# A change to a kernel

A Trainium2 kernel in raw Bass. Each change is traced through the code before it is run; then its result is given, and at the end why.

## The inputs

From the reference program:

~~~python
kernel_name = 'mk_adj_resnorm_d1_adj_256_c655f7'
_drawn_inputs = setup_inputs
def setup_inputs(seed: int = 0):
    np.random.seed(seed)
    _w = jnp.asarray
    def _rec_inputs():
        import jax
        import jax.numpy as jnp
        _gk = jax.random.key(seed)
        x = -0.0005207 + 1.001 * jax.random.normal(jax.random.fold_in(_gk, 1), (8, 2048, 256), jnp.float32)
        _a = jax.random.bernoulli(jax.random.fold_in(_gk, 2), 0.015625, (8, 2048, 2048))
        _a = jnp.logical_or(_a, jnp.swapaxes(_a, -1, -2))
        _a = jnp.logical_or(_a, jnp.eye(2048, dtype=bool))
        adj = _a.astype(jnp.int32)
        return x, adj
    x, adj = _rec_inputs()
    def _L0_gnn_setup():
        import jax, jax.numpy as jnp
        import numpy as np
        NEG_INF = -1000000000.0
        LRELU_ALPHA = 0.2
        key = jax.random.key(seed)
        k1, k2, k3, k4, k5 = jax.random.split(key, 5)
        B, N, Din, H, F = (8, 1024, 256, 4, 64)
        X = jax.random.normal(k1, (B, N, Din), dtype=jnp.float32)
        A = jax.random.randint(k2, (B, N, N), 0, 2).astype(jnp.int32)
        W = jax.random.normal(k3, (Din, H * F), dtype=jnp.float32) * np.sqrt(2.0 / (Din + H * F))
        a_src = jax.random.normal(k4, (H, F), dtype=jnp.float32) * np.sqrt(2.0 / (1 + F))
        a_dst = jax.random.normal(k5, (H, F), dtype=jnp.float32) * np.sqrt(2.0 / (1 + F))
        return {'X': X, 'A': A, 'W': W, 'a_src': a_src, 'a_dst': a_dst}
    _L0_gnn_all = _L0_gnn_setup()
    _L0_gnn_in = {k: v for k, v in _L0_gnn_all.items() if k in ('W', 'a_src', 'a_dst', )}
    del _L0_gnn_all
    return {
        "x": x,
        "adj": adj,
        "L0_gnn_W": _L0_gnn_in["W"],
        "L0_gnn_a_src": _L0_gnn_in["a_src"],
        "L0_gnn_a_dst": _L0_gnn_in["a_dst"],
    }
def setup_inputs(seed=0):
    import zlib
    import numpy as np
    out = dict(_drawn_inputs(seed))
    spreads = {}
    factors = {}
    for name, (base, spread) in spreads.items():
        noise = np.random.default_rng([zlib.crc32(name.encode()), seed]).standard_normal(out[name].shape)
        drawn = base * np.exp(spread * noise) if base else spread * noise
        out[name] = jnp.asarray(drawn.astype(out[name].dtype))
    for name, factor in factors.items():
        out[name] = (out[name] * factor).astype(out[name].dtype)
    return out
~~~

## The kernel

This version passes the check below.

~~~python
import numpy as np
import concourse.bass as bass
from concourse import mybir
from contextlib import ExitStack
F32, F16, BF16 = mybir.dt.float32, mybir.dt.float16, mybir.dt.bfloat16
F8, I32, U8 = mybir.dt.float8e4, mybir.dt.int32, mybir.dt.uint8
ALU, ACT, AX = mybir.AluOpType, mybir.ActivationFunctionType, mybir.AxisListType
ON_SCALAR = (4, 3, 3, 3)
def gat_resnorm(nc, x, adj, w, a_src, a_dst, out):
    B, N, D = x.shape
    H, F = a_src.shape
    P = 128
    NK = N // (2 * P)
    NJ = 2 * NK
    HALF = N // 2
    NI = HALF // P
    C = F + 1
    UB = 2 * H
    NCH = NK // 2
    NP = NI // 2
    DC = D // P
    WC = D + 2 * H
    SLOPE = 0.2
    ONE = 8
    BIG = float(2.0 ** 100)
    VSCALE = float(2.0 ** 14)
    TINY = float(2.0 ** -80)
    ONES = ONE * 0x01010101
    x_pairs = x.rearrange("b (k p e) d -> b k p e d", p=P, e=2)
    out_pairs = out.rearrange("b (k p e) d -> b k p e d", p=P, e=2)
    adj_tiles = adj.rearrange("b (t p) j -> (b t) p j", p=P)
    s_rows = nc.dram_tensor("s_rows", (B, H, N), F32).ap()
    ctx = ExitStack()
    with ctx:
        def sb(name, shape, dt):
            return ctx.enter_context(nc.sbuf_tensor(name, shape, dt))
        def pb(name, shape, dt):
            return ctx.enter_context(nc.psum_tensor(name, shape, dt))
        def sem(name):
            return ctx.enter_context(nc.semaphore(name))
        pos = sb("pos", [P, 2, NK, 2 * HALF], U8)
        neg = sb("neg", [P, 2, NK, 2 * HALF], U8)
        sign = sb("sign", [P, 2, 2, 2 * HALF], U8)
        adjT = sb("adjT", [P, 2, NK, 2 * HALF], U8)
        adj_in = sb("adj_in", [P, 2, N // 2], I32)
        adj_code = sb("adj_code", [P, 2, N], U8)
        values = sb("values", [P, H, NJ, 2, 2 * C], F16)
        wh = sb("wh", [P, NJ, H, C], F32)
        sd = sb("sd", [P, 2 * H, NK, 2], F32)
        s_bc = sb("s_bc", [P, 2, HALF], F32)
        x_in = sb("x_in", [P, 2, 2, D], F32)
        xT = sb("xT", [P, 2, DC, P], F32)
        w_aug = sb("w_aug", [P, DC, WC], F32)
        sums = sb("sums", [P, 2, 2, 2, 2 * C], F32)
        part = sb("part", [P, 2, 2, C], F32)
        row = sb("row", [P, NI, C], F32)
        heads = sb("heads", [P, 2, NI, H * F], F32)
        resid = sb("resid", [P, 2, 2, D], F32)
        expo = sb("expo", [P, 2, D], F32)
        scaled = sb("scaled", [P, NK, C], F32)
        wh_sum = sb("wh_sum", [P, 2, H, F], F32)
        mean_w = sb("mean_w", [P, P], F32)
        id32 = sb("id32", [P, P], F32)
        id16 = sb("id16", [P, P], BF16)
        ones = sb("ones", [P, NJ * H], F32)
        neg_d = sb("neg_d", [P, H, NK, 2], F32)
        big_d = sb("big_d", [P, H, NK, 2], F32)
        shifted = sb("shifted", [P, H, NJ], F32)
        above = sb("above", [P, 3, H, NJ], F32)
        edge = sb("edge", [P, 2, H, NJ], F32)
        edge_n = sb("edge_n", [P, 2, H, NJ], F32)
        alpha_next = sb("alpha_next", [P, 2, H, NJ], F32)
        alpha = sb("alpha", [P, 2, H, NJ], F32)
        fold_next = sb("fold_next", [P, H, C], F32)
        fold = sb("fold", [P, H, C], F32)
        small = sb("small", [P, 64], F32)
        top, top_all = small[:, 0:H + 1], small[:, 5:5 + H + 1]
        w_top = small[:, 10:14]
        recip, recip_w = small[:, 14:14 + NI], small[:, 22:22 + NI]
        stats = small[:, 30:42].rearrange("p (t n) -> p t n", t=2)
        moments = small[:, 42:46].rearrange("p (t n) -> p t n", t=2)
        var_eps, rstd, minus_half = small[:, 46:48], small[:, 48:50], small[:, 50:52]
        sT = x_in[0:H * NK, 0, 0, :].rearrange("p (n e) -> p n e", e=2)
        a_bc = values[:, 0, :, :, :].rearrange("p a b c -> p (a b c)").bitcast(F32)[:, 0:2 * H * F]
        a_prod = values[:, 1, :, :, :].rearrange("p a b c -> p (a b c)").bitcast(F32)[:, 0:H * F]
        acc = pb("acc", [P, 4, 512], F32)
        adj_ps = pb("adj_ps", [P, NK, P], BF16)
        wh_ps = pb("wh_ps", [P, 2, 512], F32)
        x_ps = pb("x_ps", [P, 512], F32)
        xT_ps = x_ps[:, :].rearrange("p (e c n) -> p e c n", e=2, c=DC)
        sT_ps = wh_ps[0:H * NK, 0, 0:2 * P].rearrange("p (e n) -> p e n", e=2)
        waits_passed = sem("waits_passed")
        w_loaded = sem("w_loaded")
        x_loaded = [sem(f"x_loaded{i}") for i in range(2)]
        s_loaded = [sem(f"s_loaded{i}") for i in range(2)]
        resid_loaded = [sem(f"resid_loaded{i}") for i in range(2)]
        adj_loaded = [sem(f"adj_loaded{i}") for i in range(2)]
        s_stored = sem("s_stored")
        out_stored = [sem(f"out_stored{i}") for i in range(2)]
        consts_made = sem("consts_made")
        waug_made = sem("waug_made")
        adj_coded = sem("adj_coded")
        adj_turned = sem("adj_turned")
        adj_kept = sem("adj_kept")
        x_turned = sem("x_turned")
        x_kept = sem("x_kept")
        wh_made = sem("wh_made")
        wh_kept = sem("wh_kept")
        s_turned = sem("s_turned")
        s_kept = sem("s_kept")
        d_flipped = sem("d_flipped")
        big_made = sem("big_made")
        scalar_signs = sem("scalar_signs")
        vector_signs = sem("vector_signs")
        masks_made = sem("masks_made")
        sums_made = sem("sums_made")
        sums_kept = sem("sums_kept")
        sums_read = sem("sums_read")
        part_steps = sem("part_steps")
        recip_made = sem("recip_made")
        heads_made = sem("heads_made")
        values_scaled = sem("values_scaled")
        highs_made = sem("highs_made")
        values_made = sem("values_made")
        tops_made = sem("tops_made")
        tops_shared = sem("tops_shared")
        factor_steps = sem("factor_steps")
        exps_made = sem("exps_made")
        wh_added = sem("wh_added")
        mean_made = sem("mean_made")
        fold_made = sem("fold_made")
        latched = sem("latched")
        wtop_latched = sem("wtop_latched")
        elu_exp = sem("elu_exp")
        norm_steps = sem("norm_steps")
        rstd_made = sem("rstd_made")
        out_made = sem("out_made")
        NCONST = 9
        LEAD = 2
        NF = 9
        NS = 7
        NADD = NJ // 2 - 1
        def wait(eng, s, value):
            if not isinstance(value, int) or value > 0:
                eng.wait_ge(s, value)
        def apart(eng):
            eng.sem_inc(waits_passed, 1)
        def batches(eng, body):
            body(0, True, False)
            with eng.Fori(1, B - 1) as b:
                body(b, False, False)
            body(B - 1, False, True)
        X_START = NI * 2 + NI // 2
        X_STEPS = 3 * NI
        def x_step(q):
            return q * (X_STEPS - 4) // (NK - 1)
        def x_pairs_at(k, t, later):
            return [q for q in range(NK) if x_step(q) + later == NI * k + t - X_START]
        V_START = NCH * (UB - 2) + 2
        def value_step_at(b, k, c, first, last):
            if k < H:
                n = NCH * (UB + k) + c - V_START
                return None if first or n >= 4 * H else (b, n // 4, n % 4)
            n = NCH * k + c - V_START
            return None if last or n < 0 else (b + 1, n // 4, n % 4)
        block = ctx.enter_context(nc.Block())
        @block.sync
        def _(sp):
            def load_x(b, q):
                wait(sp, x_turned, NK * b + q - 1)
                apart(sp)
                if q == 0:
                    wait(sp, s_stored, 16 * b)
                apart(sp)
                sp.dma_start(x_in[:, q % 2, :, :], x_pairs[b, q, :, :, :]).then_inc(x_loaded[q % 2], 16)
            def load_s(b, k):
                u = UB * b + k
                if k == 0:
                    wait(sp, s_stored, 16 * (b + 1))
                    apart(sp)
                wait(sp, scalar_signs, NCH * (u - 1))
                apart(sp)
                wait(sp, vector_signs, (4 * NCH - sum(ON_SCALAR)) * (u - 1))
                apart(sp)
                half, h = k // H, k % H
                sp.dma_start(s_bc[:, k % 2, :],
                             s_rows[b, h:h + 1, half * HALF:(half + 1) * HALF].to_broadcast([P, HALF])
                             ).then_inc(s_loaded[k % 2], 16)
            def store_s(b):
                wait(sp, s_kept, b + 1)
                apart(sp)
                sp.dma_start(s_rows[b, :, :].rearrange("h (k n) -> (h k) n", k=NK),
                             x_in[0:H * NK, 0, 0, :]).then_inc(s_stored, 16)
            def load_resid(b, k):
                wait(sp, out_stored[k % 2], 8 * (UB * b + k - k % 2))
                apart(sp)
                sp.dma_start(resid[:, k % 2, :, :], x_pairs[b, k, :, :, :]).then_inc(resid_loaded[k % 2], 16)
            def store_out(b, k):
                r = UB * b + k
                wait(sp, out_made, 2 * (r + 1))
                apart(sp)
                sp.dma_start(out_pairs[b, k, :, :, :], resid[:, k % 2, :, :]).then_inc(out_stored[k % 2], 16)
            for c in range(DC):
                sp.dma_start(w_aug[:, c, 0:D], w[c * P:(c + 1) * P, :]).then_inc(w_loaded, 16)
            for i, a in enumerate((a_src, a_dst)):
                sp.dma_start(a_bc[:, i * H * F:(i + 1) * H * F],
                             a.rearrange("(o h) f -> o (h f)", o=1).to_broadcast([P, H * F])
                             ).then_inc(w_loaded, 16)
            def load_adj(n, i):
                wait(sp, adj_coded, 2 * (n - 1) + i + 1)
                apart(sp)
                sp.dma_start(adj_in[:, i, :], adj_tiles[n, :, i * (N // 2):(i + 1) * (N // 2)]
                             ).then_inc(adj_loaded[i], 16)
            for q in range(NK):
                load_x(0, q)
                load_adj(q, 0)
                load_adj(q, 1)
            for n in range(NI, NI + 4):
                load_adj(n, 0)
                load_adj(n, 1)
            store_s(0)
            load_s(0, 0)
            load_s(0, 1)
            load_adj(NI + 4, 0)
            load_adj(NI + 4, 1)
            def slot(b, k, first, last):
                if k < UB - 2:
                    load_s(b, k + 2)
                elif not last:
                    load_s(b + 1, k + 2 - UB)
                if not (first and k < 5):
                    store_out(b if k >= 5 else b - 1, (k - 5) % UB)
                if not (first and k < 3):
                    load_resid(b if k >= 3 else b - 1, (k - 3) % UB)
                for i in range(4):
                    n = 2 * NI * b + 2 * k + NI + 5 + i // 2
                    if not last or 2 * NI * (B - 1) + 2 * k + NI + 5 + i // 2 < 2 * NI * B:
                        load_adj(n, i % 2)
                    if not last and i % 2:
                        for q in {(1, 1): (0,), (1, 3): (1,), (2, 3): (2, 3), (3, 1): (4,),
                                  (3, 3): (5,), (4, 1): (6, 7)}.get((k, i), ()):
                            load_x(b + 1, q)
                if k == UB - 3 and not last:
                    store_s(b + 1)
            def body(b, first, last):
                for k in range(UB):
                    slot(b, k, first, last)
            batches(sp, body)
            for k in range(3, UB):
                store_out(B - 1, k)
                if k + 2 < UB and k >= 3:
                    load_resid(B - 1, k + 2)
            for i in range(2):
                sp.wait_ge(out_stored[i], 16 * UB * B // 2)
        @block.gpsimd
        def _(pool):
            def scale_values(b, h, i):
                g, t0 = i // 2, (i % 2) * NK
                step = 4 * (H * b + h) + i
                if i == 0:
                    wait(pool, factor_steps, NF * (b + 1))
                wait(pool, values_made, step)
                pool.tensor_tensor(scaled[:, :, :], wh[:, t0:t0 + NK, h, :],
                                   edge_n[:, g, h, t0:t0 + NK].unsqueeze(2).to_broadcast([P, NK, C]),
                                   ALU.mult).then_inc(values_scaled, 1)
            def low_values(b, h, i):
                g, t0 = i // 2, (i % 2) * NK
                step = 4 * (H * b + h) + i
                wait(pool, highs_made, step + 1)
                pool.tensor_tensor(values[:, h, t0:t0 + NK, g, C:2 * C], scaled[:, :, :],
                                   values[:, h, t0:t0 + NK, g, 0:C], ALU.subtract).then_inc(values_made, 1)
            def share_tops(b):
                wait(pool, tops_made, 2 * (b + 1))
                apart(pool)
                pool.partition_all_reduce(top_all[:, :], top[:, :], P, bass.bass_isa.ReduceOp.max
                                          ).then_inc(tops_shared, 1)
            def add_wh(b, adds):
                for i in adds:
                    a = wh[:, 0:2, :, 0:F] if i == 0 else wh_sum[:, :, :, :]
                    wait(pool, wh_kept, 2 * (NK * b + i + 2))
                    if i == 0:
                        wait(pool, mean_made, b)
                    wait(pool, wh_added, NADD * b + i)
                    pool.tensor_tensor(wh_sum[:, :, :, :], a, wh[:, 2 * i + 2:2 * i + 4, :, 0:F],
                                       ALU.add).then_inc(wh_added, 1)
            def latch(b):
                wait(pool, heads_made, UB * b)
                wait(pool, exps_made, 4 * (b + 1))
                wait(pool, fold_made, b + 1)
                wait(pool, part_steps, 3 * NP * UB * b)
                apart(pool)
                pool.tensor_scalar(alpha[:, :, :, :], alpha_next[:, :, :, :], 1.0, 0.0, ALU.mult, ALU.add
                                   ).then_inc(latched, 1)
                pool.tensor_scalar(fold[:, :, :], fold_next[:, :, :], 1.0, 0.0, ALU.mult, ALU.add
                                   ).then_inc(latched, 1)
                wait(pool, latched, 2 * (b + 1))
            def epilogue(b, k, c):
                half, h, i = k // H, k % H, c % 2
                m = NP * (UB * b + k) + c
                t0 = half * NI + 2 * c
                s = sums[:, i, :, :, :]
                wait(pool, sums_kept, m + 1)
                wait(pool, part_steps, 3 * m)
                pool.tensor_tensor(part[:, :, :, :], s[:, :, :, 0:C], s[:, :, :, C:2 * C], ALU.add
                                   ).then_inc(sums_read, 1)
                wait(pool, sums_read, m + 1)
                al = alpha[:, :, h, t0:t0 + 2].rearrange("p g t -> p t g").unsqueeze(3)
                pool.tensor_tensor(part[:, :, :, :], part[:, :, :, :], al.to_broadcast([P, 2, 2, C]),
                                   ALU.mult).then_inc(part_steps, 1)
                wait(pool, part_steps, 3 * m + 1)
                r = row[:, 2 * c:2 * c + 2, :]
                pool.tensor_tensor(r, part[:, :, 0, :], part[:, :, 1, :], ALU.add).then_inc(part_steps, 1)
                wait(pool, part_steps, 3 * m + 2)
                pool.tensor_tensor(r, r, fold[:, h, :].unsqueeze(1).to_broadcast([P, 2, C]), ALU.add
                                   ).then_inc(part_steps, 1)
            def finish_heads(b, k):
                half, h = k // H, k % H
                u = UB * b + k
                wait(pool, recip_made, 2 * (u + 1))
                wait(pool, out_made, 2 * (UB * b + half * H - H))
                pool.tensor_tensor(heads[:, half, :, h * F:(h + 1) * F], row[:, :, 0:F],
                                   recip_w[:, :].unsqueeze(2).to_broadcast([P, NI, F]), ALU.mult
                                   ).then_inc(heads_made, 1)
                wait(pool, heads_made, u + 1)
            def inv_std(b, k):
                r = UB * b + k
                wait(pool, norm_steps, NS * (r + 1))
                pool.tensor_tensor(rstd[:, :], var_eps[:, :], minus_half[:, :], ALU.pow).then_inc(rstd_made, 1)
            for ident in (id32, id16):
                pool.memset(ident[:, :], 0.0).then_inc(consts_made, 1)
            pool.memset(mean_w[:, :], TINY / N).then_inc(consts_made, 1)
            pool.memset(minus_half[:, :], -0.5).then_inc(consts_made, 1)
            pool.memset(ones[:, :], 1.0).then_inc(consts_made, 1)
            pool.memset(fold_next[:, :, :], TINY).then_inc(consts_made, 1)
            pool.memset(wh[:, :, :, F:C], 1.0).then_inc(consts_made, 1)
            pool.wait_ge(consts_made, NCONST - 2)
            for ident in (id32, id16):
                pool.affine_select(out=ident[:, :], in_=ident[:, :], compare_op=ALU.not_equal, fill=1.0, base=0,
                                   pattern=[[-1, P]], channel_multiplier=1).then_inc(consts_made, 1)
            add_wh(0, range(NADD))
            share_tops(0)
            for h in range(H):
                for i in range(4):
                    scale_values(0, h, i)
                    low_values(0, h, i)
            def slot(b, k, first, last):
                if not (first and k == 0):
                    finish_heads(b if k else b - 1, (k - 1) % UB)
                if k == 0:
                    latch(b)
                for c in range(NP):
                    v = value_step_at(b, k, c, first, last)
                    if v:
                        scale_values(*v)
                    if k == UB - 3 and c == 3 and not last:
                        share_tops(b + 1)
                    epilogue(b, k, c)
                    if v:
                        low_values(*v)
                    if not last:
                        adds = {(4, 0): (0, 1, 2), (5, 0): (3, 4), (5, 3): (5,), (6, 0): (6,)}.get((k, c), ())
                        add_wh(b + 1, adds)
                if not (first and k < 4):
                    inv_std(b if k >= 4 else b - 1, (k - 4) % UB)
            def body(b, first, last):
                for k in range(UB):
                    slot(b, k, first, last)
            batches(pool, body)
            finish_heads(B - 1, UB - 1)
            for k in range(4, UB):
                inv_std(B - 1, k)
        @block.scalar
        def _(act):
            def keep_xT(b, q):
                wait(act, x_turned, NK * b + q + 1)
                wait(act, wh_made, NK * b + q)
                act.activation(xT[:, :, :, :], xT_ps, ACT.Copy).then_inc(x_kept, 1)
            def keep_wh(b, q):
                wait(act, wh_made, NK * b + q + 1)
                if q == 0:
                    wait(act, values_made, 4 * H * b)
                    wait(act, wh_added, NADD * b)
                    wait(act, factor_steps, NF * b)
                    wait(act, d_flipped, b)
                    wait(act, s_turned, b)
                act.activation(wh[:, 2 * q:2 * q + 2, :, 0:F],
                               wh_ps[:, :, 0:D].rearrange("p e (h f) -> p e h f", h=H), ACT.Copy
                               ).then_inc(wh_kept, 1)
                act.activation(sd[:, :, q, :], wh_ps[:, :, D:WC].rearrange("p e c -> p c e"), ACT.Copy
                               ).then_inc(wh_kept, 1)
            def factor_exps(b):
                def f(n):
                    wait(act, factor_steps, NF * b + n)
                wait(act, latched, 2 * b)
                f(4)
                act.activation(edge[:, 0, :, :], shifted[:, :, :], ACT.Exp).then_inc(exps_made, 1)
                act.activation(edge[:, 1, :, :], shifted[:, :, :], ACT.Exp, scale=SLOPE).then_inc(exps_made, 1)
                f(7)
                act.activation(alpha_next[:, 0, :, :], above[:, 1, :, :], ACT.Exp, scale=1 - SLOPE
                               ).then_inc(exps_made, 1)
                act.activation(alpha_next[:, 1, :, :], above[:, 2, :, :], ACT.Exp, scale=SLOPE - 1
                               ).then_inc(exps_made, 1)
            def make_big(b):
                wait(act, wh_kept, 2 * NK * (b + 1))
                wait(act, scalar_signs, NCH * UB * b)
                act.activation(big_d[:, :, :, :], sd[:, H:2 * H, :, :], ACT.Copy, scale=BIG).then_inc(big_made, 1)
                wait(act, big_made, b + 1)
            def signs(b, k, c):
                h = k % H
                m = NCH * (UB * b + k) + c
                if c == 0:
                    wait(act, s_loaded[k % 2], 8 * (UB * b + k - k % 2) + 16)
                wait(act, masks_made, 2 * (m - 1))
                apart(act)
                for i in range(ON_SCALAR[c]):
                    kk, e = i // 2, i % 2
                    a = act.activation(sign[:, c % 2, kk, e:2 * HALF:2].bitcast(F8), s_bc[:, k % 2, :], ACT.Relu,
                                       bias=big_d[:, h, 2 * c + kk, e:e + 1], scale=BIG, saturate=False)
                a.then_inc(scalar_signs, 1)
            def keep_sums(b, k, c):
                m = NP * (UB * b + k) + c
                bank = (2 * c) % 4
                wait(act, sums_made, m + 1)
                wait(act, sums_read, m - 1)
                act.activation(sums[:, c % 2, :, :, :].rearrange("p t g n -> p t (g n)"),
                               acc[:, bank:bank + 2, 0:4 * C], ACT.Copy).then_inc(sums_kept, 1)
            def elu_part(b, k):
                half, c, r = k // H, k % H, UB * b + k
                wait(act, heads_made, UB * b + (half + 1) * H)
                wait(act, norm_steps, NS * (r - 1) + 2)
                act.activation(expo[:, :, :], heads[:, half, 2 * c:2 * c + 2, :], ACT.Exp).then_inc(elu_exp, 1)
            def high_values(b, h, i):
                g, t0 = i // 2, (i % 2) * NK
                step = 4 * (H * b + h) + i
                wait(act, values_scaled, step + 1)
                if i == 0:
                    wait(act, sums_made, NP * (UB * b - H + h + 1))
                act.activation(values[:, h, t0:t0 + NK, g, 0:C], scaled[:, :, :], ACT.Copy).then_inc(highs_made, 1)
            for q in range(NK):
                keep_xT(0, q)
                keep_wh(0, q)
            make_big(0)
            factor_exps(0)
            for h in range(H):
                for i in range(4):
                    high_values(0, h, i)
                signs(0, 0, h)
            for c in range(LEAD):
                signs(0, 1, c)
            def slot(b, k, first, last):
                for c in range(NCH):
                    ahead = k + 1 + (c + LEAD) // NCH
                    if ahead == UB and c + LEAD == NCH and not last:
                        make_big(b + 1)
                    if ahead < UB:
                        signs(b, ahead, (c + LEAD) % NCH)
                    elif not last:
                        signs(b + 1, ahead - UB, (c + LEAD) % NCH)
                    if not last:
                        for t in (2 * c, 2 * c + 1):
                            for q in x_pairs_at(k, t, 3):
                                keep_wh(b + 1, q)
                            for q in x_pairs_at(k, t, 1):
                                keep_xT(b + 1, q)
                    v = value_step_at(b, k, c, first, last)
                    if v:
                        high_values(*v)
                    keep_sums(b, k, c)
                    if c == 0 and k == UB - 2 and not last:
                        factor_exps(b + 1)
                    if c == 2 and not (first and k < 4):
                        elu_part(b if k >= 4 else b - 1, (k - 4) % UB)
            def body(b, first, last):
                for k in range(UB):
                    slot(b, k, first, last)
            batches(act, body)
            for k in range(4, UB):
                elu_part(B - 1, k)
        @block.vector
        def _(dve):
            def code_adj(n, i, half):
                wait(dve, adj_loaded[half], 16 * (n + 1))
                if half == 0:
                    wait(dve, adj_turned, n - 1)
                dve.tensor_scalar(adj_code[:, i, half * (N // 2):(half + 1) * (N // 2)], adj_in[:, half, :],
                                  0.0, float(ONE - 1), ALU.is_gt, ALU.add).then_inc(adj_coded, 1)
            def keep_adj(n, g, half, t):
                wait(dve, adj_turned, n + 1)
                wait(dve, masks_made, 2 * NCH * H * (g - 1))
                dve.tensor_copy(adjT[:, half, :, 2 * t * P:2 * (t + 1) * P].bitcast(I32),
                                adj_ps[:, :, :].bitcast(I32)).then_inc(adj_kept, 1)
            def keep_s(b):
                wait(dve, s_turned, b + 1)
                wait(dve, x_turned, NK * (b + 1))
                dve.tensor_copy(sT.rearrange("p n e -> p e n"), sT_ps).then_inc(s_kept, 1)
            def tops(b):
                wait(dve, wh_kept, 2 * NK * (b + 1))
                wait(dve, tops_shared, b)
                dve.tensor_reduce(top[:, 0:H], sd[:, H:2 * H, :, :], AX.XY, ALU.max).then_inc(tops_made, 1)
                dve.tensor_reduce(top[:, H:H + 1], wh[:, :, :, 0:F], AX.XYZ, ALU.max,
                                  apply_absolute_value=True).then_inc(tops_made, 1)
            def factors(b):
                n = [0]
                def step(ins):
                    n[0] += 1
                    ins.then_inc(factor_steps, 1)
                    wait(dve, factor_steps, NF * b + n[0])
                s = sd[:, 0:H, :, :].rearrange("p h k e -> p h (k e)")
                d = sd[:, H:2 * H, :, :].rearrange("p h k e -> p h (k e)")
                D_bc = top_all[:, 0:H].unsqueeze(2).to_broadcast([P, H, NJ])
                wait(dve, tops_shared, b + 1)
                wait(dve, wtop_latched, b)
                step(dve.tensor_scalar(w_top[:, 0:1], top_all[:, H:H + 1], 1e-30, None, ALU.max))
                step(dve.reciprocal(w_top[:, 1:2], w_top[:, 0:1]))
                step(dve.tensor_scalar(w_top[:, 2:3], w_top[:, 1:2], VSCALE, None, ALU.mult))
                step(dve.tensor_tensor(shifted[:, :, :], d, D_bc, ALU.subtract))
                step(dve.tensor_tensor(above[:, 0, :, :], s, D_bc, ALU.add))
                step(dve.tensor_scalar(above[:, 1, :, :], above[:, 0, :, :], 0.0, None, ALU.min))
                step(dve.tensor_scalar(above[:, 2, :, :], above[:, 0, :, :], 0.0, None, ALU.max))
            def factors_end(b):
                dve.tensor_scalar(wh[:, :, :, F], ones[:, :].rearrange("p (j h) -> p j h", h=H), w_top[:, 0:1], None,
                                  ALU.mult).then_inc(factor_steps, 1)
                wait(dve, exps_made, 4 * b + 2)
                wait(dve, values_made, 4 * H * b)
                dve.tensor_scalar(edge_n[:, :, :, :], edge[:, :, :, :], w_top[:, 2:3], None, ALU.mult
                                  ).then_inc(factor_steps, 1)
            def make_fold(b):
                wait(dve, mean_made, b + 1)
                wait(dve, latched, 2 * b)
                dve.tensor_scalar(fold_next[:, :, 0:F], wh_ps[:, 1, 0:H * F].rearrange("p (h f) -> p h f", h=H),
                                  w_top[:, 1:2], None, ALU.mult).then_inc(fold_made, 1)
            def flip_d(b):
                wait(dve, vector_signs, (4 * NCH - sum(ON_SCALAR)) * UB * b)
                dve.tensor_scalar(neg_d[:, :, :, :], sd[:, H:2 * H, :, :], -1.0, None, ALU.mult
                                  ).then_inc(d_flipped, 1)
                wait(dve, d_flipped, b + 1)
            def signs(b, k, c):
                h = k % H
                m = NCH * (UB * b + k) + c
                if c == 0:
                    wait(dve, s_loaded[k % 2], 8 * (UB * b + k - k % 2) + 16)
                for i in range(ON_SCALAR[c], 4):
                    kk, e = i // 2, i % 2
                    wait(dve, masks_made, 2 * (m - 1))
                    dve.tensor_scalar(sign[:, c % 2, kk, e:2 * HALF:2], s_bc[:, k % 2, :],
                                      neg_d[:, h, 2 * c + kk, e:e + 1], float(ONE), ALU.is_gt, ALU.mult
                                      ).then_inc(vector_signs, 1)
            def masks(b, k, c):
                half, u = k // H, UB * b + k
                m = NCH * u + c
                per_unit = 4 * NCH - sum(ON_SCALAR)
                if c == 0:
                    wait(dve, adj_kept, NI * (2 * b + half + 1))
                    wait(dve, sums_made, NP * (u - 1))
                wait(dve, scalar_signs, m + 1)
                wait(dve, vector_signs, per_unit * u + sum(4 - n for n in ON_SCALAR[0:c + 1]))
                def words(t):
                    return t.rearrange("p k n -> p (k n)").bitcast(I32)
                sg = words(sign[:, c % 2, :, :])
                ad = words(adjT[:, half, 2 * c:2 * c + 2, :])
                dve.tensor_tensor(words(pos[:, k % 2, 2 * c:2 * c + 2, :]), sg, ad, ALU.bitwise_and
                                  ).then_inc(masks_made, 1)
                dve.scalar_tensor_tensor(words(neg[:, k % 2, 2 * c:2 * c + 2, :]), sg, ONES, ad,
                                         ALU.bitwise_xor, ALU.bitwise_and).then_inc(masks_made, 1)
            def make_recip(b, k):
                u = UB * b + k
                wait(dve, part_steps, 3 * NP * (u + 1))
                wait(dve, heads_made, u)
                dve.reciprocal(recip[:, :], row[:, :, F]).then_inc(recip_made, 1)
                wait(dve, recip_made, 2 * u + 1)
                dve.tensor_scalar(recip_w[:, :], recip[:, :], w_top[:, 3:4], None, ALU.mult).then_inc(recip_made, 1)
            def latch_top(b):
                wait(dve, factor_steps, NF * b + 1)
                wait(dve, recip_made, 2 * UB * b)
                dve.tensor_copy(w_top[:, 3:4], w_top[:, 0:1]).then_inc(wtop_latched, 1)
                wait(dve, wtop_latched, b + 1)
            def norm_start(b, k):
                half, c, i, r = k // H, k % H, k % 2, UB * b + k
                n = [0]
                def step(ins):
                    n[0] += 1
                    ins.then_inc(norm_steps, 1)
                wait(dve, elu_exp, r + 1)
                wait(dve, resid_loaded[i], 8 * (UB * b + k - i) + 16)
                res = resid[:, i, :, :]
                step(dve.scalar_tensor_tensor(expo[:, :, :], expo[:, :, :], 1.0, res, ALU.min, ALU.add))
                wait(dve, norm_steps, NS * r + 1)
                step(dve.scalar_tensor_tensor(res, heads[:, half, 2 * c:2 * c + 2, :], 0.0, expo[:, :, :],
                                              ALU.max, ALU.add))
                wait(dve, norm_steps, NS * r + 2)
                for t in range(2):
                    step(dve.bn_stats(stats[:, t, :], resid[:, i, t, :]))
                wait(dve, norm_steps, NS * r + 4)
                apart(dve)
                for t in range(2):
                    step(dve.bn_aggr(moments[:, t, :], stats[:, t, :]))
                wait(dve, norm_steps, NS * r + 6)
                wait(dve, rstd_made, r)
                step(dve.tensor_scalar(var_eps[:, :], moments[:, :, 1], 1e-5, None, ALU.add))
            def norm_end(b, k):
                i, r = k % 2, UB * b + k
                wait(dve, rstd_made, r + 1)
                for t in range(2):
                    dve.tensor_scalar(resid[:, i, t, :], resid[:, i, t, :], moments[:, t, 0:1], rstd[:, t:t + 1],
                                      ALU.subtract, ALU.mult).then_inc(out_made, 1)
                wait(dve, out_made, 2 * (r + 1))
            dve.wait_ge(w_loaded, 16 * (DC + 2))
            done = 0
            for c in range(DC):
                for i in range(2):
                    wait(dve, waug_made, done)
                    dve.tensor_tensor(a_prod, w_aug[:, c, 0:D], a_bc[:, i * D:(i + 1) * D], ALU.mult
                                      ).then_inc(waug_made, 1)
                    dve.wait_ge(waug_made, done + 1)
                    dve.tensor_reduce(w_aug[:, c, D + i * H:D + (i + 1) * H],
                                      a_prod.rearrange("p (h f) -> p h f", h=H), AX.X, ALU.add
                                      ).then_inc(waug_made, 1)
                    done += 2
            for n in range(NI):
                code_adj(n, n % 2, 0)
                code_adj(n, n % 2, 1)
                if n:
                    keep_adj(n - 1, 0, 0, n - 1)
            keep_adj(NI - 1, 0, 0, NI - 1)
            for n in range(NI, NI + 2):
                code_adj(n, n % 2, 0)
                code_adj(n, n % 2, 1)
            for n in range(NI, NI + 2):
                keep_adj(n, 1, 1, n - NI)
                code_adj(n + 2, n % 2, 0)
                code_adj(n + 2, n % 2, 1)
            keep_s(0)
            tops(0)
            flip_d(0)
            factors(0)
            factors_end(0)
            make_fold(0)
            for c in range(NCH):
                signs(0, 0, c)
                masks(0, 0, c)
            def slot(b, k, first, last):
                more = not (last and k == UB - 1)
                nb, nk = (b, k + 1) if k < UB - 1 else (b + 1, 0)
                turn = not last or k < H - 1
                code = not last or k < H - 2
                n0 = 2 * NI * b + 2 * k + NI + 2
                g = 2 * nb + nk // H + 1
                half, t0 = (nk // H + 1) % 2, 2 * (nk % H)
                if k == UB - 1 and more:
                    flip_d(nb)
                for c in range(NCH):
                    if more:
                        signs(nb, nk, c)
                        masks(nb, nk, c)
                    if c == 0 and not (first and k == 0):
                        make_recip(b if k else b - 1, (k - 1) % UB)
                    if c == 0 and k == 0:
                        latch_top(b)
                    if c == 0 and not (first and k < 5):
                        norm_end(b if k >= 5 else b - 1, (k - 5) % UB)
                    if c == 1 and turn:
                        keep_adj(n0, g, half, t0)
                    if c == 3 and not (first and k < 4):
                        norm_start(b if k >= 4 else b - 1, (k - 4) % UB)
                    if c == 3 and turn:
                        keep_adj(n0 + 1, g, half, t0 + 1)
                    if code:
                        code_adj(n0 + 2 + c // 2, c // 2, c % 2)
                    if k == UB - 3 and c == 2 and not last:
                        keep_s(b + 1)
                        tops(b + 1)
                    if k == UB - 2 and not last:
                        if c == 0:
                            factors(b + 1)
                        if c == 1:
                            factors_end(b + 1)
                        if c == 3:
                            make_fold(b + 1)
            def body(b, first, last):
                for k in range(UB):
                    slot(b, k, first, last)
            batches(dve, body)
            make_recip(B - 1, UB - 1)
            norm_end(B - 1, 3)
            for k in range(4, UB):
                norm_start(B - 1, k)
                norm_end(B - 1, k)
        @block.tensor
        def _(pe):
            def turn_adj(n, i):
                wait(pe, adj_coded, 2 * (n + 1))
                wait(pe, adj_kept, n)
                for kk in range(NK):
                    t = pe.transpose(adj_ps[:, kk, :],
                                     adj_code[:, i, 2 * P * kk:2 * P * (kk + 1)].bitcast(BF16), id16[:, :])
                t.then_inc(adj_turned, 1)
            def turn_x(b, q):
                wait(pe, x_loaded[q % 2], 16 * (NK // 2 * b + q // 2 + 1))
                wait(pe, x_kept, NK * b + q)
                for e in range(2):
                    for c in range(DC):
                        t = pe.transpose(xT_ps[:, e, c, :], x_in[:, q % 2, e, c * P:(c + 1) * P], id32[:, :])
                t.then_inc(x_turned, 1)
            def project(b, q):
                wait(pe, x_kept, NK * b + q + 1)
                wait(pe, wh_kept, 2 * (NK * b + q))
                if q == 0:
                    wait(pe, fold_made, b)
                for e in range(2):
                    for c in range(DC):
                        t = pe.matmul(wh_ps[:, e, 0:WC], xT[:, e, c, :], w_aug[:, c, :],
                                      start=(c == 0), stop=(c == DC - 1))
                t.then_inc(wh_made, 1)
            def turn_s(b):
                wait(pe, wh_kept, 2 * NK * (b + 1))
                for e in range(2):
                    t = pe.transpose(sT_ps[:, e, :], sd[:, 0:H, :, e].rearrange("p h k -> p (h k)"), id32[:, :])
                t.then_inc(s_turned, 1)
            def mean(b):
                wait(pe, wh_added, NADD * (b + 1))
                for t in range(2):
                    m = pe.matmul(wh_ps[:, 1, 0:H * F], mean_w[:, :], wh_sum[:, t, :, :].rearrange("p h f -> p (h f)"),
                                  start=(t == 0), stop=(t == 1))
                m.then_inc(mean_made, 1)
            def row_tile(b, k, t):
                h = k % H
                m = NP * (UB * b + k) + t // 2
                if t == 0:
                    wait(pe, masks_made, 2 * NCH * (UB * b + k + 1))
                    wait(pe, values_made, 4 * (H * b + h + 1))
                if t % 2 == 0:
                    wait(pe, sums_kept, m - 1)
                    apart(pe)
                for g, mask in enumerate((pos, neg)):
                    rows = mask[:, k % 2, :, :].rearrange("p k (q n r e) -> p k q r e n", n=P, r=2, e=2)
                    for j in range(NJ):
                        i = pe.matmul(acc[:, t % 4, 2 * C * g:2 * C * (g + 1)],
                                      rows[:, j // 2, t // 2, t % 2, j % 2, :].bitcast(F8),
                                      values[:, h, j, g, :], start=(j == 0), stop=(j == NJ - 1))
                if t % 2:
                    i.then_inc(sums_made, 1)
            pe.wait_ge(consts_made, NCONST)
            pe.wait_ge(waug_made, 4 * DC)
            for q in range(NK):
                turn_x(0, q)
                project(0, q)
                turn_adj(q, q % 2)
            for n in range(NI, NI + 2):
                turn_adj(n, n % 2)
            turn_s(0)
            mean(0)
            def slot(b, k, first, last):
                for t in range(NI):
                    if not last:
                        for q in x_pairs_at(k, t, 2):
                            project(b + 1, q)
                        for q in x_pairs_at(k, t, 0):
                            turn_x(b + 1, q)
                    if t == 5 and k == UB - 3 and not last:
                        turn_s(b + 1)
                    if t == 3 and k == UB - 2 and not last:
                        mean(b + 1)
                    row_tile(b, k, t)
                    if t in (2, 5) and (not last or k < H - 1):
                        n = 2 * NI * b + 2 * k + NI + 2 + (t == 5)
                        turn_adj(n, int(t == 5))
            def body(b, first, last):
                for k in range(UB):
                    slot(b, k, first, last)
            batches(pe, body)
_INS = ['x', 'adj', 'L0_gnn_W', 'L0_gnn_a_src', 'L0_gnn_a_dst']
def kernel(**inputs):
    import numpy as _np
    import concourse.bacc as _bacc
    from concourse import mybir as _mybir
    from concourse.bass_utils import run_bass_kernel_spmd as _run
    nc = _bacc.Bacc("TRN2", target_bir_lowering=False, num_devices=1, dynamic_dma_scratch_size=2048)
    arrays, args = {}, []
    for name in _INS:
        a = _np.ascontiguousarray(inputs[name])
        arrays[f"in_{name}_dram"] = a
        args.append(nc.dram_tensor(f"in_{name}_dram", a.shape, _mybir.dt.from_np(a.dtype), kind="ExternalInput").ap())
    shape = inputs['x'].shape
    args.append(nc.dram_tensor("out_0_dram", shape, _mybir.dt.float32, kind="ExternalOutput").ap())
    gat_resnorm(nc, *args)
    r = _run(nc, [arrays], core_ids=[0])
    return r.results[0]["out_0_dram"]
~~~

## The check

Each version is built for the chip and then run in the instruction-level simulator with its race detector on. The run must end, and the outputs must be finite and agree with the reference within bounds. A version can fail by a data race, a semaphore race, a deadlock, NaN or inf, wrong values, a read of memory that it has not written, or a refusal by the build. The simulator fills memory that was never written with NaN and refuses most reads of bytes that still belong to an earlier tile.

## Change 1, to the kernel above

~~~diff
--- before.py
+++ after.py
@@ -150,10 +150,9 @@
             with eng.Fori(1, B - 1) as b:
                 body(b, False, False)
             body(B - 1, False, True)
-        X_START = NI * 2 + NI // 2
-        X_STEPS = 3 * NI
+        X_START = NI * 2 + 2
         def x_step(q):
-            return q * (X_STEPS - 4) // (NK - 1)
+            return 3 * q
         def x_pairs_at(k, t, later):
             return [q for q in range(NK) if x_step(q) + later == NI * k + t - X_START]
         V_START = NCH * (UB - 2) + 2
@@ -163,6 +162,7 @@
                 return None if first or n >= 4 * H else (b, n // 4, n % 4)
             n = NCH * k + c - V_START
             return None if last or n < 0 else (b + 1, n // 4, n % 4)
+        X_LOADS = [(1, 1), (1, 3), (2, 1), (2, 2), (3, 0), (3, 2), (4, 0), (4, 1)]
         block = ctx.enter_context(nc.Block())
         @block.sync
         def _(sp):
@@ -222,7 +222,6 @@
             load_s(0, 0)
             load_s(0, 1)
             load_adj(NI + 4, 0)
-            load_adj(NI + 4, 1)
             def slot(b, k, first, last):
                 if k < UB - 2:
                     load_s(b, k + 2)
@@ -232,14 +231,12 @@
                     store_out(b if k >= 5 else b - 1, (k - 5) % UB)
                 if not (first and k < 3):
                     load_resid(b if k >= 3 else b - 1, (k - 3) % UB)
-                for i in range(4):
-                    n = 2 * NI * b + 2 * k + NI + 5 + i // 2
-                    if not last or 2 * NI * (B - 1) + 2 * k + NI + 5 + i // 2 < 2 * NI * B:
-                        load_adj(n, i % 2)
-                    if not last and i % 2:
-                        for q in {(1, 1): (0,), (1, 3): (1,), (2, 3): (2, 3), (3, 1): (4,),
-                                  (3, 3): (5,), (4, 1): (6, 7)}.get((k, i), ()):
-                            load_x(b + 1, q)
+                for c in range(NCH):
+                    n = 2 * k + NI + 4 + (c + 1) // 2
+                    if not last or n < 2 * NI:
+                        load_adj(2 * NI * b + n, (c + 1) % 2)
+                    if not last and (k, c) in X_LOADS:
+                        load_x(b + 1, X_LOADS.index((k, c)))
                 if k == UB - 3 and not last:
                     store_s(b + 1)
             def body(b, first, last):
@@ -449,6 +446,12 @@
                 signs(0, 1, c)
             def slot(b, k, first, last):
                 for c in range(NCH):
+                    if not last:
+                        for t in (2 * c, 2 * c + 1):
+                            for q in x_pairs_at(k, t, 4):
+                                keep_wh(b + 1, q)
+                            for q in x_pairs_at(k, t, 1):
+                                keep_xT(b + 1, q)
                     ahead = k + 1 + (c + LEAD) // NCH
                     if ahead == UB and c + LEAD == NCH and not last:
                         make_big(b + 1)
@@ -456,12 +459,6 @@
                         signs(b, ahead, (c + LEAD) % NCH)
                     elif not last:
                         signs(b + 1, ahead - UB, (c + LEAD) % NCH)
-                    if not last:
-                        for t in (2 * c, 2 * c + 1):
-                            for q in x_pairs_at(k, t, 3):
-                                keep_wh(b + 1, q)
-                            for q in x_pairs_at(k, t, 1):
-                                keep_xT(b + 1, q)
                     v = value_step_at(b, k, c, first, last)
                     if v:
                         high_values(*v)
@@ -628,7 +625,8 @@
             for n in range(NI, NI + 2):
                 keep_adj(n, 1, 1, n - NI)
                 code_adj(n + 2, n % 2, 0)
-                code_adj(n + 2, n % 2, 1)
+                if n == NI:
+                    code_adj(n + 2, n % 2, 1)
             keep_s(0)
             tops(0)
             flip_d(0)
@@ -664,8 +662,10 @@
                         norm_start(b if k >= 4 else b - 1, (k - 4) % UB)
                     if c == 3 and turn:
                         keep_adj(n0 + 1, g, half, t0 + 1)
-                    if code:
-                        code_adj(n0 + 2 + c // 2, c // 2, c % 2)
+                    if c == 0 and turn:
+                        code_adj(n0 + 1, 1, 1)
+                    elif c and code:
+                        code_adj(n0 + 2 + c // 3, c // 3, int(c == 2))
                     if k == UB - 3 and c == 2 and not last:
                         keep_s(b + 1)
                         tops(b + 1)
@@ -752,7 +752,7 @@
             def slot(b, k, first, last):
                 for t in range(NI):
                     if not last:
-                        for q in x_pairs_at(k, t, 2):
+                        for q in x_pairs_at(k, t, 3):
                             project(b + 1, q)
                         for q in x_pairs_at(k, t, 0):
                             turn_x(b + 1, q)
~~~

### Trace

**Step 1: the hunks.**
- H1: `X_START` goes from 20 to 18 and `x_step(q)` from 0,2,5,...,20 to `3 * q`. This affects turn_x, project, keep_xT and keep_wh (x_ps, xT, wh_ps).
- H2: `X_LOADS` is a new list of (k, c) places.
- H3: the sync prologue loses `load_adj(NI + 4, 1)`.
- H4: the sync slot loop loads adj one half later and takes x loads from `X_LOADS`.
- H5 and H6: ACT's keep_wh and keep_xT move ahead of signs, and keep_wh uses offset 4.
- H7: the DVE prologue skips `code_adj(11, 1, 1)`.
- H8: the DVE slot codes one half later.
- H9: PE's project uses offset 3.

Constants: NK=8, NJ=16, NI=8, H=4, UB=8, NCH=NP=4, B=8. T = 8k+t, and b' = b+1.

**Step 2: adj sequence on DVE.** Is every half coded once and in order? The prologue codes tiles 0..10 whole and then (11, half 0). Slot k has n0 = 16b+2k+10. At c=0 it codes (n0+1, 1), at c=1 (n0+2, 0), at c=2 (n0+2, 1), and at c=3 (n0+3, 0), since c//3=1 and int(c==2)=0. The next slot's c=0 codes (n0+3, 1).
- First trip: (11,1), (12,0), (12,1), (13,0).
- Last batch: k=1 ends with (16b+15, 0). At k=2 `turn` is true and codes (16b+15, 1), while `code` is false for the rest. From k=3 there is nothing. All 16 tiles are covered.
- Buffer index: n0+1 is odd and uses i=1; n0+2 is even and uses i=0; n0+3 uses i=1. These match `turn_adj`, which reads 0 at t=2 and 1 at t=5.

**Step 3: adj_code reuse.** The half-1 write waits for no turn. Its half 0 comes earlier on DVE and waits `adj_turned, n - 1`, so tile n-2 has already left that buffer. Since `wait(dve, ...)` stands in the same in-order stream, the later half is covered too. At c=3, `keep_adj(n0 + 1)` first waits adj_turned n0+2, exactly what code (n0+3, 0) needs. No overwrite is possible.

**Step 4: adj sequence on sync.** The prologue ends with load (12,0), waiting adj_coded 23. The DVE prologue makes 22+1 = 23, so it is met. In slot k, c=0..3 load local tiles (2k+12,1), (2k+13,0), (2k+13,1), (2k+14,0). Slot 7 ends with 28 half 0, and the next batch's slot 0 loads 16+12 = 28 half 1. The last batch stops at n<16: k=1 loads (14,1), (15,0), (15,1), and its c=3 tile is 16, so it is skipped. No half is lost or out of bounds. `n` is a Python integer in the test, so the loop variable enters only through `2 * NI * b + n`.

Each load waits for the previous tile's same half to be coded. That protects adj_in and leaves only one DMA in flight per `adj_loaded[i]`, so the mixed-completion hazard the Trainium skill describes under "Why a DMA increments its semaphore by 16 and not by 1" does not arise.

**Step 5: sync against DVE, a cycle?** DVE (k,2) codes (2k+12,1), loaded by sync (k,0), which waits for DVE (k,0). DVE (k,3) needs the load at sync (k,1), which waits for DVE (k,1). DVE (k,0) and (k,1) use loads from sync slot k-1, at c=2 and c=3. The sync slot opens with `store_out` for k-5, made by norm_end at DVE (k,0) before any load of this slot is needed. Each edge goes backward in time.

**Step 6: PE against the later coding.** turn_adj(n0+1) at t=5 now needs DVE (k,0) instead of (k-1,3). That chunk waits for masks (sums of units before k), `make_recip(k-1)` (pool's unit k-1) and norm_end (pool's inv_std of slot k-1). None needs PE beyond slot k-1. turn_adj also waits adj_kept n0+1, from DVE (k,1), which needs PE only to t=2. It can proceed.

**Step 7: x schedule.** With k=T//8 and q=0..7:
- turn_x at T=18,21,24,27,30,33,36,39.
- keep_xT at 19,22,...,40.
- project at 21,24,...,42.
- keep_wh at 22,25,...,43.

At T=24 PE does project(1) and then turn_x(2). project(1) needs x_kept for q=1 and wh_kept for q=0, both issued by ACT at T=22 in (2,3). There ACT issues keep_wh(0), then keep_xT(1). keep_wh(0) needs project(0) at T=21; keep_xT(1) needs turn 1 at T=21 and wh_made for q=0. The single xT and x_ps buffers stay guarded by `wh_made` and `x_kept`. turn_x(3) at T=27 needs keep_xT(2) at T=25, ACT (3,0). For q=7: turn at (4,7), keep_xT at (5,0), project at (5,2), keep_wh at ACT (5,1).

**Step 8: does ACT block before keep_sums?** keep_wh(7) in ACT (5,1) waits for project(7), which PE issues before `row_tile(5,2)`. PE arrives there needing sums only through earlier pairs. Elsewhere each keep at T waits for PE at T-1, ahead of that row tile. Of the kept sums, those tiles need only pair m-2, which ACT has passed.

Can the moved keeps starve signs that PE needs? ACT issues signs two chunks ahead of DVE. The keeps in ACT (k,3) may need PE past turn_adj at t=5, hence DVE (k,1), which uses signs (k+1,1) issued at ACT (k-1,3). So the signs after the keeps are not needed. keep_wh(0) also waits values_made 16b'. value_step_at gives n=6+4k+c, so n=15 falls at (2,1), before (2,3).

**Step 9: X_LOADS against turns.** load_x(q) waits for turn q-2:
- q2 at (2,1) needs T=18.
- q3 at (2,2) needs T=21.
- q4 at (3,0) needs T=24.
- q5 at (3,2) needs T=27.
- q6 at (4,0) needs T=30.
- q7 at (4,1) needs T=33.

PE at T=21 needs load q1 from (1,3) and ACT (2,1). T=24 needs q2. T=27 needs q3, loaded a slot before. T=30, in (3,6), needs q4 plus turn_adj(17), coded at DVE (3,0) from the load at sync (2,2). T=33 needs q5. ACT's unit-(k+2) signs need load_s at the start of sync slot k, which stands before these stalls. No cycle forms. In-flight x DMAs sharing a semaphore are separated by turn q-2, which itself waited for its load. load_x(0) still waits s_stored 16b' before reusing x_in slot 0.

**Step 10: consumers of wh.** The adds at pool (4,0) need q≤3 (kept T=31); (5,0) needs q≤5 (T=37); (5,3) needs q≤6 (T=40); (6,0) needs q≤7 (T=43). turn_s at PE (5,5) waits for all wh_kept, with project(7) already issued at (5,2). keep_s at DVE (5,2) waits for that and for all x_turned, then overwrites x_in. make_big at ACT (6,2) is later still. In wh_ps, turn_s waits for ACT's last read, and the next batch's project waits fold_made, which follows keep_s on DVE. No bank is shared unsynchronised.

**Step 11: weighing.** No operand, shape or buffer size changes, and X_STEPS has no remaining reader. The tightest new dependency is sync (2,2): load_x(3) waits for PE T=21 while later adj loads queue behind it. `wait(sp, x_turned, NK * b + q - 1)` is met because PE needs ACT (2,1) and, from sync, only earlier loads. The riskiest memory access is the displaced half-1 write of adj_code, closed by half 0's `wait(dve, adj_turned, n - 1)`. The forecast is that the version passes.

Verdict before the run: it passes the check (chance of passing: 91 in 100).

### Result

The version passed the check.

## Why change 1 passed

A near version deadlocked:

~~~text
DeadlockException: Deadlock detected!
simulate(): machine quiescent with 5 timeline(s) still parked — deadlock:
  Core 0: PE waits for SP, SP waits for DVE, DVE waits for PE.
  The program has branches, so an instruction said to be still to come may never run.
  Core 0: PE is stuck at I-8382 (EventSemaphore, just before kernel.py:704): x_loaded1 (Sem103) is 112 and must be >= 128. SP I-294 (DMACopy, kernel.py:174) would add 16, but comes 4 instructions after I-289, where SP is stuck; 4 more instructions would add to it.
[cut]
~~~

From that version to this one:

~~~diff
--- before.py
+++ after.py
@@ -163,4 +163,5 @@
             n = NCH * k + c - V_START
             return None if last or n < 0 else (b + 1, n // 4, n % 4)
+        X_LOADS = [(1, 1), (1, 3), (2, 1), (2, 2), (3, 0), (3, 2), (4, 0), (4, 1)]
         block = ctx.enter_context(nc.Block())
         @block.sync
@@ -222,5 +223,4 @@
             load_s(0, 1)
             load_adj(NI + 4, 0)
-            load_adj(NI + 4, 1)
             def slot(b, k, first, last):
                 if k < UB - 2:
@@ -232,12 +232,10 @@
                 if not (first and k < 3):
                     load_resid(b if k >= 3 else b - 1, (k - 3) % UB)
-                for i in range(4):
-                    n = 2 * NI * b + 2 * k + NI + 5 + i // 2
-                    if not last or 2 * NI * (B - 1) + 2 * k + NI + 5 + i // 2 < 2 * NI * B:
-                        load_adj(n, i % 2)
-                    if not last and i % 2:
-                        for q in {(1, 1): (0,), (1, 3): (1,), (2, 1): (2,), (2, 3): (3,), (3, 1): (4,),
-                                  (3, 3): (5,), (4, 1): (6,), (4, 3): (7,)}.get((k, i), ()):
-                            load_x(b + 1, q)
+                for c in range(NCH):
+                    n = 2 * k + NI + 4 + (c + 1) // 2
+                    if not last or n < 2 * NI:
+                        load_adj(2 * NI * b + n, (c + 1) % 2)
+                    if not last and (k, c) in X_LOADS:
+                        load_x(b + 1, X_LOADS.index((k, c)))
                 if k == UB - 3 and not last:
                     store_s(b + 1)
~~~

It holds because sync issues the last x load before any wait that needs the rest of PE's slot 4. In `X_LOADS` the entry for q=7 is `(4, 1)`. With b=0, sync slot 4 loads adj (20, half 1) and (21, half 0), then x pair 7. Those adj waits need DVE (4,0) and (4,1). The x wait needs the turn of pair 5, at PE (4,1), since T=33. None of these waits needs PE to pass `turn_x` for q=7 at T=39, (4,7), so the load can always be issued.

The near version loaded x 7 after adj (22, half 1). The message fits: `x_loaded1` must be 128 = 16 * (4 * 1 + 7 // 2 + 1), so PE is at q=7 of batch 1. SP is stuck before that load, likely in `wait(sp, adj_coded, 2 * (n - 1) + i + 1)` for n=22, i=1, which asks for 44. Count 44 is `code_adj` of (21, half 1), made at DVE (5,0). That place comes after `masks` for unit 6, whose first chunk waits `sums_made` 4 * 5 = 20, and so for row tile (4,7), which PE issues after the blocked `turn_x`. PE, SP and DVE close the cycle.

The rule comes from the code and the message: each engine's stream stops at an unmet wait, so a load queued behind it cannot help.

On a chip. No chip run of this version is shown, and a pass in the simulator leaves that open.

The trace in hindsight. The forecast was right. Steps 4, 5 and 9 carry it: the adj order matches DVE's coding order, and the x loads were compared with the turns. One detail in Step 5 is false: the sync slot opens with `load_s`, and `store_out` comes after it; the conclusion there does not depend on this.

The coverage has a gap at the decisive place. Step 9 follows the supply side at T=21, 24, 27, 30 and 33 and then says "No cycle forms", without T=36 (q=6) or T=39 (q=7). The near version stopped at T=39. Step 9 does give q=7's load place, (4,1), and its need, T=33. Step 5 gives the DVE chunks behind the adj waits, so the closing facts are there but not joined. Step 11 ranks sync (2,2) as tightest; the run shown points to slot 4.

The pass settles the deadlock doubt in the simulator. No step rested on left-out lines.

To carry over. When loads of several kinds share one issuing queue and a change moves when their consumers free them, check for every load, the last included, that each wait ahead of it can be met before its consumer's stall.
